# A change to a kernel

A Trainium2 kernel in raw Bass. Each change is traced through the code before it is run; then its result is given, and at the end why.

## The inputs

From the reference program:

~~~python
kernel_name = 'mk_adaln_d2_jaxref_r8_4572e6'
~~~

The reference program's inputs, by name, type and shape:

~~~text
L0_attn_x: float32 [2, 1024, 128]
L0_attn_W_r: float32 [128, 128]
L0_attn_b_r: float32 [128]
L0_attn_W_k: float32 [128, 128]
L0_attn_b_k: float32 [128]
L0_attn_W_v: float32 [128, 128]
L0_attn_b_v: float32 [128]
L0_attn_W_td: float32 [128, 128]
L0_attn_b_td: float32 [128]
L0_attn_global_decay: float32 [128]
L0_ffn_wqkv: float32 [2, 128, 1536]
L0_ffn_q_scale: float32 [2, 64]
L0_ffn_k_scale: float32 [2, 64]
L0_ffn_wo: float32 [2, 512, 128]
L0_ffn_ln_g: float32 [2, 128]
L0_ffn_ln_b: float32 [2, 128]
L0_ffn_w1: float32 [2, 128, 682]
L0_ffn_b1: float32 [2, 682]
L0_ffn_w2: float32 [2, 341, 128]
L0_ffn_b2: float32 [2, 128]
L0_c: float32 [2, 128]
L0_wmod: float32 [128, 768]
L1_attn_nu_log: float32 [64]
L1_attn_theta_log: float32 [64]
L1_attn_gamma_log: float32 [64]
L1_attn_B_re: float32 [64, 128]
L1_attn_B_im: float32 [64, 128]
L1_attn_C_re: float32 [128, 64]
L1_attn_C_im: float32 [128, 64]
L1_attn_D: float32 [128, 128]
L1_ffn_router_w: float32 [8, 128]
L1_ffn_router_bias: float32 [8]
L1_ffn_sw1: float32 [128, 256]
L1_ffn_sw3: float32 [128, 256]
L1_ffn_sw2: float32 [256, 128]
L1_ffn_ew1: float32 [8, 128, 128]
L1_ffn_ew2: float32 [8, 128, 128]
L1_c: float32 [2, 128]
L1_wmod: float32 [128, 768]
~~~

## The kernel

This version passes the check below. Parts that the changes do not touch are left out, as marked.

~~~python
from contextlib import ExitStack
import numpy as np
import concourse.bass as bass
from concourse import mybir
F32 = mybir.dt.float32
BF16 = mybir.dt.bfloat16
I32 = mybir.dt.int32
ALU = mybir.AluOpType
ACT = mybir.ActivationFunctionType
AX = mybir.AxisListType
P = 128
B, T = 2, 1024
NTOK = B * T
NT = NTOK // P
GW = 512
NG = NTOK // GW
GPB = NG // B
TPG = GW // P
LAYERS = 2
H, DH = 8, 64
W = 64
INNER = H * DH
# ... lines 23 to 25 left out
SEQ = 16
NCH = T // SEQ
PASSES = 4
EPS = 1e-5
# ... lines 30 to 36 left out
SA, CA, GA, SB, CB, GB = range(6)
class Steps:
    def __init__(self, eng, sem):
        self.eng, self.sem, self.base, self.n = eng, sem, 0, 0
    def did(self, ins):
        ins.then_inc(self.sem, 1)
        self.n += 1
    def sync(self):
        self.eng.wait_ge(self.sem, self.base + self.n)
    def one(self, ins):
        self.did(ins)
        self.sync()
    def enter(self, i, per):
        self.start, self.per = self.base + self.n, per
        self.base, self.n = self.start + i * per, 0
    def leave(self, times):
        assert self.n == self.per, (self.n, self.per)
        self.base, self.n = self.start + times * self.per, 0
def program(nc, a, out):
    with ExitStack() as ctx:
        def sb(name, shape, dt=F32):
            return ctx.enter_context(nc.sbuf_tensor(name, shape, dt))
# ... lines 59 to 68 left out
        wqkv = sb("wqkv", [P, 3 * INNER])
# ... lines 70 to 78 left out
        before = sb("before", [P, NE, NE])
# ... lines 80 to 82 left out
        half = sb("half", [P, 16])
        mod = sb("mod", [P, 2, 6, 2])
# ... lines 85 to 90 left out
        x_cm = sb("x_cm", [P, NTOK])
        z = sb("z", [P, NTOK])
        hsA = sb("hsA", [P, NTOK])
# ... lines 94 to 96 left out
        ek, gek, ekv, sab, sbb, _, rsg = (big[:, i, :] for i in range(7))
        oT = big[:, 0:4, :]
        hsM = big[:, 4, :]
        ew1 = big[:, 6, 0:NE * P].rearrange("p (e n) -> p e n", e=NE)
        ew2 = big[:, 6, NE * P:].rearrange("p (e n) -> p e n", e=NE)
        tcos = big[:, 5, T:]
# ... lines 103 to 112 stand in the diff
        rb = sb("rb", [P, 2 * INNER])
        qkn = sb("qkn", [P, 2 * INNER])
        ssq = sb("ssq", [P, 16])
# ... lines 116 to 123 left out
        ph = vAB[:, :, :, :].rearrange("p k u n -> p (k u n)").rearrange("p (j b c) -> p j b c", j=SEQ, b=B)
        cur = z[:, :].rearrange("p (j b c) -> p j b c", j=SEQ, b=B)
        sums = sb("sums", [P, 2, H])
        orc = sb("orc", [P, H])
        osb = sb("osb", [P, INNER])
        gel = sb("gel", [P, 2, GW])
        hg = sb("hg", [P, 3, GW])
        vst = sb("vst", [P, B, NCH])
        cend = sb("cend", [P, B, NCH])
# ... lines 133 to 138 stand in the diff
        psO = ps("psO", [P, 2, GW])
# ... lines 140 to 146 stand in the diff
            dve dve_b act_own pool_own fallback fallback_b rope_ready tabs_phase tabs_ready z_ready hsA_ready
            k_mm q_mm sq_k sq_q ssq_k ssq_q rope_k rope_q sum_k sum_q ssq_max rn_ready q_ready k_ready
            v_fill v_evac qT_fill qT_evac kT_fill kT_evac pT_fill pT_evac oT_fill oT_evac
            s_done negmax p_ready pv_done va_up0 va_up1 va_low0 va_low1 o_norm
# ... lines 151 to 156 left out
        def gsl(g):
            return slice(g * GW, (g + 1) * GW)
        def bof(g):
            return g // GPB
        def ln_no(stage, g):
            return stage * NG + g
# ... lines 163 to 187 left out
        def by_chunk(row, g):
            return row[:, gsl(g)].rearrange("p (c j) -> p c j", j=SEQ)
        def of_group(steps, g, first):
            at = first + g % GPB * (NCH // GPB)
            return steps[:, :, bof(g), at:at + NCH // GPB].rearrange("p j c -> p c j")
        def tile(i):
            return slice(i * P, (i + 1) * P)
        LEAD = 3
        def has(i):
            return 0 <= i < NT
# ... lines 198 to 219 left out
        def _(sp):
            xr = a["x"].rearrange("b t d -> (b t) d").rearrange("(n p) d -> p n d", p=P)
            for g in range(NG):
                sp.dma_start(xt[:, g * TPG:(g + 1) * TPG, :], xr[:, g * TPG:(g + 1) * TPG, :]).then_inc(s[f"ld_x{g}"], 16)
                if g == 0:
                    sp.dma_start(wmod[:, 0, :], a["wmod"][:, 0, :]).then_inc(s["ld_wm0"], 16)
            sp.dma_start(wrkv[:, :, :], a["wrkv"]).then_inc(s["ld_wr"], 16)
            sp.dma_start(identb[:, :], a["identb"]).then_inc(s["ld_wa"], 16)
            sp.dma_start(ropeb[:, :, :, :], a["rope"]).then_inc(s["ld_wa"], 16)
            sp.dma_start(masks[:, :, :, :], a["masks"]).then_inc(s["ld_wa"], 16)
            sp.dma_start(qks[:, :, :, :], a["qks"].to_broadcast([P, 2, 2, DH])).then_inc(s["ld_wa"], 16)
            sp.dma_start(wmod[:, 1, :], a["wmod"][:, 1, :]).then_inc(s["ld_wm1"], 16)
            sp.dma_start(tvec, a["tvec"].to_broadcast([P, T])).then_inc(s["ld_lru"], 16)
            sp.dma_start(wlru[:, :, :], a["wlru"]).then_inc(s["ld_lru"], 16)
            def v_halves(l, i):
                n, u = l * NT + i, i % 2
                sp.wait_ge(s["v_evac"], n + 1)
                sp.dma_start(vA[0:64, u, :], vB[0:64, u, :]).then_inc(s[f"va_low{u}"], 16)
                if has(i + 1):
# ... lines 239 to 244 stand in the diff
                sp.dma_start(wqkv[:, :], a["wqkv"][l]).then_inc(s["ld_wq"], 16)
                if l:
                    sp.wait_ge(s["z_ready"], NG * l)
                sp.dma_start(wo[:, :, :], a["wo"][l].rearrange("(c p) n -> p c n", p=P)).then_inc(s["ld_wl"], 16)
                sp.dma_start(w1[:, :], a["w1"][l]).then_inc(s["ld_wl"], 16)
                sp.dma_start(w2[:, 0:2, :], a["w2"][l, 0:256, :].rearrange("(c p) n -> p c n", p=P)).then_inc(s["ld_wl"], 16)
                sp.dma_start(w2[0:HID - 256, 2, :], a["w2"][l, 256:HID, :]).then_inc(s["ld_wl"], 16)
                if l == 0:
                    for dst, name in ((wsh[:, :, :], "wsh"), (wsh2[:, :, :], "wsh2"), (wrt[:, :], "wrt"),
                                      (before[:, :, :], "before")):
                        sp.dma_start(dst, a[name]).then_inc(s["ld_moe"], 16)
                    sp.dma_start(rbias[:, :], a["rbias"].to_broadcast([P, NE])).then_inc(s["ld_moe"], 16)
# ... lines 257 to 262 stand in the diff
            for g in range(NG):
                sp.wait_ge(s["out_ready"], TPG * (g + 1))
                sp.dma_start(outr[:, g * TPG:(g + 1) * TPG, :], big[:, 4, gsl(g)].rearrange("p (n d) -> p n d", n=TPG)).then_inc(s["st_out"], 16)
            sp.wait_ge(s["st_out"], 16 * NG)
        @block.scalar
        def _(act):
            act.dma_start(ident[:, :], a["ident"]).then_inc(s["ld_c"], 16)
            act.dma_start(vec[:, :], a["vec"]).then_inc(s["ld_c"], 16)
            own = Steps(act, s["act_own"])
            act.wait_ge(s["ld_c"], 32)
            act.activation(silc[:, :], vec[:, V_C:V_C + 4], ACT.Silu).then_inc(s["silu_c"], 1)
            def ln_norm(n, src=None):
                act.wait_ge(s["ln_rstd"], n + 1)
                if n >= 2:
# ... lines 277 to 284 stand in the diff
            def mixer_norm(g):
                ln_norm(ln_no(0, g), xt[:, g * TPG:(g + 1) * TPG, :])
            def mixer_x(g):
                act.wait_ge(s["xT_fill"], g + 1)
                act.activation(x_cm[:, gsl(g)], psT0[:, :], ACT.Copy).then_inc(s["xT_evac"], 1)
            def load_table(function):
                act.activation(sc[:, 9:10], half[:, 0:1], function).then_inc(s["table"], 1)
            def mixer_out(g):
                if g == 0:
                    act.wait_ge(s["mod_fin"], 1)
# ... lines 295 to 299 left out
            act.wait_ge(s["init"], 2)
            load_table(ACT.Exp)
            mixer_out(0)
            for g in range(NG):
                act.wait_ge(s["kv_mm"], 2 * g + 1)
                own.one(act.activation(ek[:, gsl(g)], psS[:, g % 2, :], ACT.Exp, bias=vec[:, V_BK:V_BK + 1]))
                if g == 0:
                    act.wait_ge(s["sc_ready"], 1)
                act.activation(ek[:, gsl(g)], ek[:, gsl(g)], ACT.Identity, bias=0.0, scale=sc[:, 1:2]).then_inc(s["ek_ready"], 1)
                act.wait_ge(s["ek_ready"], g + 1)
                act.activation(gek[:, gsl(g)], ek[:, gsl(g)], ACT.Identity, bias=sc[:, 3:4], scale=sc[:, 2:3]).then_inc(s["gek_ready"], 1)
# ... lines 311 to 315 left out
            for g in range(NG):
                act.wait_ge(s["r_mm"], g + 1)
                own.one(act.activation(rsg[:, gsl(g)], psQK[:, g % 2, :], ACT.Sigmoid, bias=vec[:, V_BR:V_BR + 1]))
                act.activation(rsg[:, gsl(g)], rsg[:, gsl(g)], ACT.Copy, scale=20.0).then_inc(s["r_ready"], 1)
            act.wait_ge(s["mod_mm"], 2)
            act.activation(modr[:, :], psO[:, 1, 0:12], ACT.Copy).then_inc(s["mod_raw"], 1)
            act.wait_ge(s["table"], 1)
            load_table(ACT.Exp)
            def squares_k(n):
                act.wait_ge(s["rope_k"], 2 * n + 2)
                if n:
                    act.wait_ge(s["ssq_k"], n)
                act.activation(sq[:, INNER:], psQK[:, 1, :], ACT.Square).then_inc(s["sq_k"], 1)
            def squares_q(n):
                act.wait_ge(s["rope_q"], 2 * n + 2)
                if n:
                    act.wait_ge(s["ssq_q"], n)
                act.activation(sq[:, 0:INNER], psQK[:, 0, :], ACT.Square).then_inc(s["sq_q"], 1)
# ... lines 334 to 345 stand in the diff
                act.wait_ge(s["v_fill"], n + 1)
                u = n % 2
                if n >= 2:
                    act.wait_ge(s[f"va_low{u}"], 16 * lows(n - 2))
                    act.wait_ge(s[f"va_up{u}"], 16 * ups(n - 2))
                elif n == 0:
                    act.wait_ge(s["x_mixed"], NG)
                act.activation(vB[:, u, :], psO[:, 1, :], ACT.Copy).then_inc(s["v_evac"], 1)
            def p_turned(n, hb):
                act.wait_ge(s["pT_fill"], 2 * n + hb + 1)
                act.activation(pT[:, 4 * hb:4 * hb + 4, :], four((psT0, psT1)[hb]), ACT.Copy).then_inc(s["pT_evac"], 1)
# ... lines 357 to 364 left out
            def o_turned(n):
                act.wait_ge(s["oT_fill"], n + 1)
                act.activation(oT[:, :, tile(n % NT)], four(psO[:, 0, :]), ACT.Copy).then_inc(s["oT_evac"], 1)
            def exps(n, hb):
                act.wait_ge(s["negmax"], 2 * n + hb + 1)
# ... lines 370 to 378 left out
            def attention(l, i):
                n = l * NT + i
                if has(i):
                    p_turned(n, 0)
                    p_turned(n, 1)
                if i == NT - 1:
                    ln_norm(ln_no(2 + l, 0))
                    mlp_ln_out(l, 0)
                    act.wait_ge(s["table"], GELU_AFTER[l])
# ... lines 388 to 406 stand in the diff
            def mlp_gelus(l, g):
                for j, (o, m) in enumerate(HCH):
                    if j == 1 and g + 1 < NG:
                        ln_norm(ln_no(2 + l, g + 1))
                    elif j and g == NG - 1 and l + 1 == LAYERS:
                        ln_norm(late_ln(0, j - 1))
# ... lines 413 to 417 left out
                    act.activation(gel[0:m, k % 2, :], psS[0:m, k % 2, :], ACT.Gelu, bias=vec[0:m, c:c + 1]).then_inc(s["gelu_done"], 1)
            for l in range(LAYERS):
                for i in range(-LEAD, NT):
                    attention(l, i)
                for g in range(NG):
# ... lines 423 to 426 left out
                    if l and g == 1:
                        act.wait_ge(s["tabs_phase"], 1)
                        act.activation(tcos, tcos, ACT.Sin, scale=TWO_PI).then_inc(s["tabs_ready"], 1)
                        act.activation(tsin[:, :], tsin[:, :], ACT.Sin, scale=sc[:, 8:9]).then_inc(s["tabs_ready"], 1)
                        act.wait_ge(s["table"], 5)
# ... lines 432 to 434 left out
                if l == 0:
                    act.wait_ge(s["table"], 3)
# ... lines 437 to 448 left out
            act.wait_ge(s["mod_fin"], 2)
# ... lines 450 to 462 left out
            act.activation(sq[:, 0:P], psQK[:, 1, 0:P], ACT.Sigmoid).then_inc(s["sig_done"], 1)
            for k in range(3, 2 * NG):
                shared_silu(k)
            act.wait_ge(s["table"], 6)
            load_table(ACT.Gelu)
            for g in range(NG):
                for e in range(NE):
# ... lines 470 to 475 left out
                    act.activation(gel[:, k % 2, :], psQK[:, k % 2, :], ACT.Gelu).then_inc(s["eh_act"], 1)
        @block.gpsimd
        def _(pool):
# ... lines 479 to 493 stand in the diff
                    src = ropeb[:, :, c, :]
                    scl = qks[:, l, c // 2, :]
                    if c % 2 == 0:
                        i = pool.tensor_tensor(dst, src, scl.unsqueeze(1).to_broadcast([P, 8, DH]), ALU.mult)
                    else:
                        r = scl.rearrange("p (a d) -> p a d", a=2)[:, ::-1, :]
                        i = pool.tensor_tensor(dst.rearrange("p n (a d) -> p n a d", a=2),
                                               src.rearrange("p n (a d) -> p n a d", a=2),
# ... lines 502 to 509 left out
            pool.tensor_scalar(sc[:, 3:4], sc[:, 1:2], 1e-6, 0.0, ALU.mult, ALU.add).then_inc(s["sc_ready"], 1)
# ... lines 511 to 519 left out
            def quotient(g):
                c = gsl(g)
                pool.wait_ge(s["rcp_ready"], g + 1)
                pool.tensor_tensor(ekv[:, c], ekv[:, c], gek[:, c], ALU.mult).then_inc(s["quot_ready"], 1)
            def current(g):
                pool.wait_ge(s["quot_ready"], g + 1)
                pool.wait_ge(s["r_ready"], g + 1)
                pool.tensor_tensor(of_group(cur, g, 0), by_chunk(ekv, g), by_chunk(rsg, g), ALU.mult).then_inc(s["cur_ready"], 1)
            for g in range(NG):
                pool.wait_ge(s["gek_ready"], g + 1)
                pool.wait_ge(s["sb_ready"], g + 1)
                pool.tensor_tensor(gek[:, gsl(g)], gek[:, gsl(g)], sbb[:, gsl(g)], ALU.add).then_inc(s["den_ready"], 1)
# ... lines 532 to 584 left out
                ts(wcs[:, 1, :], wlru[:, 3, :], c(11), 0.0, ALU.mult, ALU.add)
            pool.wait_ge(s["r_ready"], NG)
            pool.wait_ge(s["cur_ready"], NG - 1)
# ... lines 588 to 594 stand in the diff
            def rope_sum(n, part):
                r = slice(part * INNER, (part + 1) * INNER)
                o = (ra_q, ra_k)[part][n % 2]
                name = "qk"[part]
                pool.wait_ge(s["rope_" + name], 2 * n + 2)
                pool.tensor_tensor(o, o, rb[:, r], ALU.add).then_inc(s["sum_" + name], 1)
            def norms(n):
# ... lines 602 to 605 left out
                pool.tensor_tensor(rn[:, :], ssq[:, :], half[:, :], ALU.pow).then_inc(s["rn_ready"], 1)
            def k_normed(n):
# ... lines 608 to 611 left out
                pool.tensor_tensor(heads(qkn[:, INNER:]), heads(ra_k[n % 2]), rn[:, 8:16].unsqueeze(2).to_broadcast([P, H, DH]),
                                   ALU.mult).then_inc(s["k_ready"], 1)
            def attention(l, i):
                n = l * NT + i
                if has(i + 2):
# ... lines 617 to 624 stand in the diff
            for l in range(LAYERS):
                for i in range(-LEAD, NT):
                    attention(l, i)
# ... lines 628 to 630 left out
                ln_rstd(ln_no(2 + l, 0))
# ... lines 632 to 649 left out
            def lru_sine(g):
# ... lines 651 to 654 left out
                pool.tensor_tensor(lru_sin[g % 2], z[:, gsl(g)], tsin[:, t], ALU.mult).then_inc(s["lru_m2"], 1)
# ... lines 656 to 666 left out
            ln_rstd(late_ln(1, 2))
            ln_rstd(late_ln(1, 3))
            pool.wait_ge(s["pairs_ready"], 2)
            own.one(pool.tensor_tensor(big4, big4, before[:, :, :].unsqueeze(1).to_broadcast(sh4), ALU.mult))
            pool.tensor_tensor(big4, big4, big5, ALU.add).then_inc(s["better_ready"], 1)
        @block.vector
# ... lines 673 to 688 stand in the diff
                dve.wait_ge(s[f"ld_x{g}"], 16)
                ln_stats(ln_no(0, g), xt[:, g * TPG:(g + 1) * TPG, :])
            mixer_stats(0)
            mixer_stats(1)
            dve.wait_ge(s["ld_c"], 32)
            def modulation(k, bank):
                dve.wait_ge(s[("mod_mm", "mod_raw")[k]], 1)
# ... lines 696 to 703 left out
                dve.tensor_copy(zero[:, 0:1], mod[:, k, 0, 0:1]).then_inc(s["mod_fin"], 1)
            modulation(0, psQK[:, 0, :])
            def ln(n):
                dve.wait_ge(s["ln_t1"], n - NG + 1)
                ln_stats(n, stat_bank(n))
# ... lines 709 to 730 left out
            def at(j):
                return ph[:, j - 1, :, 1:NCH + 1] if j else ph[:, SEQ - 1, :, 0:NCH]
            both = [own, Steps(dve, s["dve_b"])]
            both[1].did(dve.memset(vst[:, 1, :], 0.0))
            def membrane_pass(steps):
                for j in range(SEQ):
                    for b in range(B):
                        steps[b].sync()
                        steps[b].did(dve.scalar_tensor_tensor(out=vst[:, b, :], in0=at(j)[:, b, :], scalar=-0.3,
                                                              in1=cur[:, j, b, :], op0=ALU.mult, op1=ALU.add))
                    for b in range(B):
                        steps[b].sync()
                        steps[b].did(dve.scalar_tensor_tensor(out=at(j + 1)[:, b, :], in0=at(j)[:, b, :], scalar=-1.0,
                                                              in1=vst[:, b, :], op0=ALU.is_lt, op1=ALU.subtract))
# ... lines 745 to 754 left out
            def checked_pass(steps):
                one = steps[0].one
                one(dve.tensor_copy(cend[:, :, :], at(0)))
                membrane_pass(steps)
                for st in steps:
                    st.sync()
                one(dve.tensor_tensor(cend[:, :, :], cend[:, :, :], at(0), ALU.not_equal))
                one(dve.tensor_reduce(cnt[:, 0:1], cend[:, :, :], AX.XY, ALU.add))
                one(dve.transpose(cntT[:, :], cnt[:, :]))
                for q in range(4):
                    steps[0].did(dve.tensor_reduce(cntf[0:1, q:q + 1], cntT[32 * q:32 * q + 1, :], AX.X, ALU.add))
                steps[0].sync()
# ... lines 767 to 774 stand in the diff
                changed = checked_pass(again)
                with dve.If(changed != 0):
                    with dve.Fori(0, NCH) as k:
                        for st in again:
                            st.enter(k, 2 * SEQ)
                        membrane_pass(again)
# ... lines 781 to 799 stand in the diff
                w = GW - (g % GPB == GPB - 1)
                dve.tensor_copy(dst[64:128, o + 1:o + 1 + w], src[64:128, o:o + w]).then_inc(s[name], 1)
            def heads(x):
                return x.rearrange("p (h d) -> p h d", h=H)
            def rope_products(n, part):
                name = "qk"[part]
                dve.wait_ge(s[name + "_mm"], n + 1)
                if n >= 2:
                    dve.wait_ge(s[name + "_ready"], n - 1)
                if n:
                    dve.wait_ge(s["sum_" + name], n)
                r = slice(part * INNER, (part + 1) * INNER)
                o = (ra_q, ra_k)[part][n % 2]
                at8 = n % (NT // B)
                dve.tensor_tensor(heads(o), heads(psQK[:, part, :]),
                                  rope[:, at8, 2 * part, :].unsqueeze(1).to_broadcast([P, H, DH]),
                                  ALU.mult).then_inc(s["rope_" + name], 1)
                dve.tensor_tensor(rb[:, r].rearrange("p (h a d) -> p h a d", h=H, a=2),
                                  psQK[:, part, :].rearrange("p (h a d) -> p h a d", h=H, a=2)[:, :, ::-1, :],
                                  rope[:, at8, 2 * part + 1, :].rearrange("p (a d) -> p a d", a=2).unsqueeze(1)
                                  .to_broadcast([P, H, 2, DH // 2]), ALU.mult).then_inc(s["rope_" + name], 1)
            def sum_squares(n, part):
                name = "qk"[part]
                dve.wait_ge(s["sq_" + name], n + 1)
                if n:
                    dve.wait_ge(s["rn_ready"], n)
                dve.tensor_reduce(ssq[:, 8 * part:8 * part + 8], heads(sq[:, part * INNER:(part + 1) * INNER]),
                                  AX.X, ALU.add).then_inc(s["ssq_" + name], 1)
# ... lines 828 to 831 left out
            def q_normed(n):
                dve.wait_ge(s["rn_ready"], n + 1)
                dve.wait_ge(s["sum_q"], n + 1)
                if n:
                    dve.wait_ge(s["qT_fill"], n)
                dve.tensor_tensor(heads(qkn[:, 0:INNER]), heads(ra_q[n % 2]), rn[:, 0:8].unsqueeze(2).to_broadcast([P, H, DH]),
                                  ALU.mult).then_inc(s["q_ready"], 1)
            def negmax(n, hb):
                dve.wait_ge(s["s_done"], 2 * n + hb + 1)
                dve.tensor_reduce(nmx[:, 4 * hb:4 * hb + 4], psS[:, hb, :].rearrange("p (h k) -> p h k", h=4),
                                  AX.X, ALU.max, negate=True).then_inc(s["negmax"], 1)
            def o_scaled(n):
                dve.wait_ge(s["pv_done"], n + 1)
                own.one(dve.reciprocal(orc[:, :], sums[:, n % 2, :]))
                if n:
                    dve.wait_ge(s["oT_fill"], n)
                dve.tensor_tensor(osb[:, :].rearrange("p (c e d) -> p c e d", c=4, e=2),
# ... lines 849 to 873 stand in the diff
                dve.tensor_tensor(z[:, gsl(g)], z[:, gsl(g)], psQK[:, 0, :], ALU.add).then_inc(s["zmid"], 1)
                dve.wait_ge(s["zmid"], n + 1)
                shifted(hsM, z, g, "hsM_ready")
            def residual(l, g):
                n = l * NG + g
                dve.wait_ge(s["w2_done"], n + 1)
                dve.scalar_tensor_tensor(out=z[:, gsl(g)], in0=w2_bank(l, g), scalar=vec[:, V_B2 + l:V_B2 + l + 1],
# ... lines 881 to 887 stand in the diff
                                             in1=x_cm[:, gsl(g)], op0=ALU.mult, op1=ALU.add).then_inc(s["x_mixed"], 1)
# ... lines 889 to 902 stand in the diff
                    mid(l, 0)
                if has(i):
                    o_scaled(n)
                if i >= NT - 2:
                    mid(l, i - NT + 3)
                if has(i + 3) and i > -LEAD:
                    sum_squares(n + 3, 1)
                    sum_squares(n + 3, 0)
# ... lines 911 to 920 stand in the diff
                def gated(g, j):
                    o, m = HCH[j]
                    n = l * NG + g
# ... lines 924 to 955 left out
            dve.wait_ge(s["x_mixed"], 2 * NG)
            dve.wait_ge(s["mod_fin"], 2)
            def lru_products(g):
# ... lines 959 to 967 left out
                dve.tensor_tensor(lru_half[g % 2], psO[:, 0, :], tsin[:, t], ALU.mult).then_inc(s["bu_half"], 1)
            def lru_scan(g):
# ... lines 970 to 972 left out
                dve.tensor_tensor_scan(z[:, gsl(g)], sc[:, 7:8].to_broadcast([P, GW]), lru_in[g % 2],
                                       0.0 if g % GPB == 0 else z[:, last:last + 1], ALU.mult, ALU.add).then_inc(s["lru_g"], 1)
# ... lines 975 to 1045 left out
            for g in range(NG):
# ... lines 1047 to 1064 left out
                i.then_inc(s["out_ready"], TPG)
        @block.tensor
        def _(pe):
            mm = pe.matmul
# ... lines 1069 to 1072 left out
            def ln_t1(n, src):
                if n > 2 * NG:
                    pe.wait_ge(s["ln_norm"], TPG * stat_before(n))
                four(stat_flat(n), lambda k: src[:, k * P:(k + 1) * P]).then_inc(s["ln_t1"], 1)
            def ln_t2(n):
                pe.wait_ge(s["ln_norm"], TPG * (n + 1))
                if n:
                    pe.wait_ge(s["ln_out"], out_before(n))
                four(out_bank(n), lambda k: lnx[:, n % 2, k, :]).then_inc(s["ln_t2"], 1)
            pe.wait_ge(s["ld_c"], 32)
            def mixer_turn(g):
# ... lines 1084 to 1086 left out
                four(psT0, lambda k: xt[:, g * TPG + k, :]).then_inc(s["xT_fill"], 1)
            def receptance(g):
                if g >= 2:
                    pe.wait_ge(s["r_ready"], g - 1)
                pe.wait_ge(s["mod_fin"], 1)
                mm(psQK[:, g % 2, :], wrkv[:, 0, :], hsA[:, gsl(g)], start=True, stop=True).then_inc(s["r_mm"], 1)
# ... lines 1093 to 1096 left out
            pe.wait_ge(s["silu_c"], 1)
            def modulation(k, bank):
# ... lines 1099 to 1102 left out
                i.then_inc(s["mod_mm"], 1)
# ... lines 1104 to 1108 left out
            for g in range(NG):
                pe.wait_ge(s["ln_out"], ln_no(0, g) + 1)
                if g >= 2:
                    pe.wait_ge(s["ek_ready"], g - 1)
                mm(psS[:, g % 2, :], wrkv[:, 1, :], hsA[:, gsl(g)], start=True, stop=True).then_inc(s["kv_mm"], 1)
                if g >= 2:
                    pe.wait_ge(s["num_ready"], g - 1)
                mm(psO[:, g % 2, :], wrkv[:, 2, :], hsA[:, gsl(g)], start=True, stop=True).then_inc(s["kv_mm"], 1)
                if g + 1 < NG:
                    mixer_turn(g + 1)
                    ln_t2(ln_no(0, g + 1))
            for g in range(NG):
# ... lines 1121 to 1170 stand in the diff
                    pe.wait_ge(s["pT_evac"], 2 * (n - 2) + 2)
                elif i == 1:
                    pe.wait_ge(s["kT_evac"], n)
                    pe.wait_ge(s["qT_evac"], n)
# ... lines 1175 to 1180 stand in the diff
                n = l * NT + i
                for hb in range(2):
                    pe.wait_ge(s["p_ready"], 8 * n + 4 * hb + 4)
                    pe.wait_ge(s[("qT_evac", "kT_evac")[hb]], min(n + 2, (l + 1) * NT))
                    four((psT0, psT1)[hb], lambda k: prob[:, 4 * hb + k, :]).then_inc(s["pT_fill"], 1)
# ... lines 1186 to 1209 left out
            def weigh_v(l, i):
# ... lines 1211 to 1217 left out
                if l and i == 0:
                    pe.wait_ge(s["z_ready"], NG * l)
                elif i == 0:
                    pe.wait_ge(s["ln_out"], ln_no(1, NG - 1) + 1)
# ... lines 1222 to 1226 left out
            def turn_o(l, i):
                n = l * NT + i
                pe.wait_ge(s["o_norm"], n + 1)
                four(psO[:, 0, :], lambda k: osb[:, k * P:(k + 1) * P]).then_inc(s["oT_fill"], 1)
            def out_proj(l, g):
                if g:
                    pe.wait_ge(s["zmid"], l * NG + g)
                for c in range(4):
                    i = mm(psQK[:, 0, :], wo[:, c, :], oT[:, c, gsl(g)], start=(c == 0), stop=(c == 3))
                i.then_inc(s["wo_done"], 1)
            def turn(l, g):
                pe.wait_ge(s["hsM_ready"], 2 * (l * NG + g + 1))
                ln_t1(ln_no(2 + l, g), hsM[:, gsl(g)])
# ... lines 1240 to 1246 stand in the diff
                    pe.wait_ge(s["rope_q"], 2 * NT * (l + 1))
                    pe.wait_ge(s["sq_q"], NT * (l + 1))
                    out_proj(l, 0)
# ... lines 1250 to 1253 left out
                if has(i):
                    turn_p(l, i)
                if has(i + 1):
# ... lines 1257 to 1271 stand in the diff
                if i == NT - 1:
                    ln_t2(ln_no(2 + l, 0))
                if i >= NT - 2:
                    out_proj(l, i - NT + 3)
                if has(i):
                    turn_o(l, i)
            def late_t1(kind, g):
                if kind == 0:
                    pe.wait_ge(s["x_mixed"], NG + g + 1)
# ... lines 1281 to 1283 left out
            for l in range(LAYERS):
                n = l * NT
                if l:
                    pe.wait_ge(s["ln_out"], ln_no(1 + l, NG - 1) + 1)
                    pe.wait_ge(s["gelu_done"], 3 * NG * l)
                    pe.wait_ge(s["hg_done"], 3 * NG * l)
                    pe.wait_ge(s["z_ready"], NG * l - 1)
# ... lines 1291 to 1294 left out
                for g in range(NG):
                    n = l * NG + g
                    if g == NG - 1 and l + 1 < LAYERS:
                        pe.wait_ge(s["ld_wq"], 16 * (l + 2))
                        pe.wait_ge(s["zmid"], n + 1)
                        pe.wait_ge(s["z_ready"], n - 1)
                        proj_qk(l + 1, 0)
                    pe.wait_ge(s["ln_out"], ln_no(2 + l, g) + 1)
                    for j, (o, m) in enumerate(HCH):
# ... lines 1304 to 1311 left out
                        mm(psO[0:m, k % 2, :], w1[:, o:o + m], hn[:, g % 2, :], start=True, stop=True).then_inc(s["a_mm"], 1)
# ... lines 1313 to 1316 left out
                    if n:
                        pe.wait_ge(s["z_ready"], n)
                    if g == NG - 2 and l + 1 < LAYERS:
                        pe.wait_ge(s["ln_norm"], TPG * (ln_no(2 + l, NG - 1) + 1))
# ... lines 1321 to 1474 left out
    before = np.broadcast_to((np.arange(NE)[None, :] < np.arange(NE)[:, None]).astype(np.float32), (P, NE, NE))
# ... lines 1476 to 1526 left out
~~~

## The check

Each version is built for the chip and then run in the instruction-level simulator with its race detector on. The run must end, and the outputs must be finite and agree with the reference within bounds. A version can fail by a data race, a semaphore race, a deadlock, NaN or inf, wrong values, a read of memory that it has not written, or a refusal by the build. The simulator fills memory that was never written with NaN and refuses most reads of bytes that still belong to an earlier tile.

## Change 1, to the kernel above

~~~diff
--- before.py
+++ after.py
@@ -103,10 +103,10 @@
         tsin = sb("tsin", [P, T])
         lnx = sb("lnx", [P, 2, TPG, P])
         st6 = sb("st6", [P, TPG, 6])
-        mv = sb("mv", [P, 2, TPG, 2])
-        nmean = sb("nmean", [P, 2, TPG])
-        nmr = sb("nmr", [P, 2, TPG])
-        rst = sb("rst", [P, 2, TPG])
+        mv = sb("mv", [P, 4, TPG, 2])
+        nmean = sb("nmean", [P, 4, TPG])
+        nmr = sb("nmr", [P, 4, TPG])
+        rst = sb("rst", [P, 4, TPG])
         hn = sb("hn", [P, 2, GW])
         sq = sb("sq", [P, 2 * INNER])
         ra = sb("ra", [P, 4 * INNER])
@@ -133,6 +133,7 @@
         cnt = sb("cnt", [P, 32])
         cntT = sb("cntT", [P, 32])
         cnti = sb("cnti", [1, 8], I32)
+        ones = sb("ones", [P, 1])
         cntf = sb("cntf", [1, 8])
         psQK = ps("psQK", [P, 2, GW])
         psS = ps("psS", [P, 2, GW])
@@ -140,7 +141,7 @@
         psT0 = ps("psT0", [P, GW])
         psT1 = ps("psT1", [P, GW])
         names = """ld_x0 ld_x1 ld_x2 ld_x3 ld_wm0 ld_wm1 ld_ew ld_c ld_wr ld_wa ld_wq ld_wl ld_lru ld_moe ld_out st_out
-            init table edges mod_raw silu_c mod_mm mod_fin sc_ready
+            init table edges mod_raw cnt_ready cnt_sum renewed spk hsA_dma1 hsA_dma2 hsA_dma3 silu_c mod_mm mod_fin sc_ready
             ln_t1 ln_var ln_rstd ln_norm ln_t2 ln_out
             xT_fill xT_evac
             kv_mm num_ready ek_ready gek_ready ekv_ready sb_ready den_ready r_mm r_ready rcp_ready quot_ready cur_ready x_mixed
@@ -239,6 +240,14 @@
                     if n:
                         sp.wait_ge(s["pv_done"], n)
                     sp.dma_start(vA[64:128, 1 - u, :], vB[64:128, u, :]).then_inc(s[f"va_up{u}"], 16)
+            def stack_in(l, g):
+                if l == 0:
+                    sp.wait_ge(s["ln_out"], ln_no(1, g) + 1)
+                else:
+                    sp.wait_ge(s["z_ready"], g + 1)
+                o, w = g * GW, GW - (g % GPB == GPB - 1)
+                sp.dma_start(hsA[0:64, o:o + GW], z[0:64, o:o + GW]).then_inc(s[f"hsA_dma{g}"], 16)
+                sp.dma_start(hsA[64:128, o + 1:o + 1 + w], z[64:128, o:o + w]).then_inc(s[f"hsA_dma{g}"], 16)
             for l in range(LAYERS):
                 if l:
                     sp.wait_ge(s["v_fill"], NT * l)
@@ -257,6 +266,8 @@
                     sp.wait_ge(s["x_mixed"], NG)
                     sp.dma_start(ew1, a["ew1"]).then_inc(s["ld_ew"], 16)
                     sp.dma_start(ew2, a["ew2"]).then_inc(s["ld_ew"], 16)
+                for g in ((1, 2, 3) if l == 0 else (3,)):
+                    stack_in(l, g)
                 for i in range(NT):
                     v_halves(l, i)
             outr = out.rearrange("b t d -> (b t) d").rearrange("(n p) d -> p n d", p=P)
@@ -277,8 +288,8 @@
                     act.wait_ge(s["ln_t2"], n - 1)
                 src = stat_bank(n) if src is None else src
                 for k in range(TPG):
-                    act.activation(lnx[:, n % 2, k, :], src[:, k, :], ACT.Identity, bias=nmr[:, n % 2, k:k + 1],
-                                   scale=rst[:, n % 2, k:k + 1]).then_inc(s["ln_norm"], 1)
+                    act.activation(lnx[:, n % 2, k, :], src[:, k, :], ACT.Identity, bias=nmr[:, n % 4, k:k + 1],
+                                   scale=rst[:, n % 4, k:k + 1]).then_inc(s["ln_norm"], 1)
             def ln_out(n, dst, scale, bias):
                 act.wait_ge(s["ln_t2"], n + 1)
                 act.activation(dst, out_bank(n), ACT.Identity, bias=bias, scale=scale).then_inc(s["ln_out"], 1)
@@ -334,12 +345,14 @@
             def stack_out(g):
                 b = bof(g)
                 ln_out(ln_no(1, g), z[:, gsl(g)], mod[:, 0, CB, b:b + 1], mod[:, 0, SB, b:b + 1])
-            for g in range(NG - 1):
-                ln_norm(ln_no(1, g))
-                stack_out(g)
-                if g == 1:
-                    squares_k(0)
-                    squares_q(0)
+            ln_norm(ln_no(1, 0))
+            stack_out(0)
+            ln_norm(ln_no(1, 1))
+            ln_norm(ln_no(1, 2))
+            stack_out(1)
+            squares_k(0)
+            squares_q(0)
+            ln_norm(ln_no(1, 3))
             def four(bank):
                 return bank.rearrange("p (c t) -> p c t", c=4)
             def v_copy(n):
@@ -388,19 +401,23 @@
                     load_table(ACT.Gelu)
                 if n == 2 - LEAD:
                     stack_out(NG - 1)
-                    v_copy(0)
                 if has(i + 3) and i > -LEAD:
                     squares_k(n + 3)
-                    squares_q(n + 3)
+                    if n == 1 - LEAD:
+                        stack_out(NG - 2)
+                    if i != 2 - LEAD:
+                        squares_q(n + 3)
+                if n == 1 - LEAD:
+                    v_copy(0)
                 if has(i + 1):
                     exps(n + 1, 0)
                     exps(n + 1, 1)
+                if i == 2 - LEAD:
+                    squares_q(n + 3)
                 if has(i + 2):
                     q_turned(n + 2)
                     k_turned(n + 2)
-                    if n == 1 - LEAD:
-                        ln_norm(ln_no(1, NG - 1))
-                    else:
+                    if n != 1 - LEAD:
                         v_copy(n + 2)
                 if has(i):
                     o_turned(n)
@@ -479,15 +496,16 @@
             own = Steps(pool, s["pool_own"])
             pool.memset(half[:, :], -0.5).then_inc(s["init"], 1)
             pool.memset(kT2[:, :, :, :], 0.0).then_inc(s["init"], 1)
-            pool.wait_ge(s["init"], 2)
+            pool.memset(ones[:, :], 1.0).then_inc(s["init"], 1)
+            pool.wait_ge(s["init"], 3)
             def copy(dst, src):
                 return pool.tensor_scalar(dst, src, 1.0, 0.0, ALU.mult, ALU.add)
             def ln_rstd(n):
                 pool.wait_ge(s["ln_var"], n + 1)
-                if n >= 2:
-                    pool.wait_ge(s["ln_norm"], TPG * (n - 1))
-                own.one(pool.tensor_tensor(rst[:, n % 2, :], mv[:, n % 2, :, 1], half[:, 0:TPG], ALU.pow))
-                pool.tensor_tensor(nmr[:, n % 2, :], nmean[:, n % 2, :], rst[:, n % 2, :], ALU.mult).then_inc(s["ln_rstd"], 1)
+                if n >= 4:
+                    pool.wait_ge(s["ln_norm"], TPG * (n - 3))
+                own.one(pool.tensor_tensor(rst[:, n % 4, :], mv[:, n % 4, :, 1], half[:, 0:TPG], ALU.pow))
+                pool.tensor_tensor(nmr[:, n % 4, :], nmean[:, n % 4, :], rst[:, n % 4, :], ALU.mult).then_inc(s["ln_rstd"], 1)
             def rope_tables(l):
                 for c in range(4):
                     dst = rope[:, :, c, :]
@@ -588,7 +606,18 @@
             for k, edge in enumerate((hsA[64:128, T:T + 1], hsA[64:128, 0:1], hsM[64:128, T:T + 1], hsM[64:128, 0:1])):
                 pool.memset(edge, 0.0).then_inc(s["edges"], 1)
                 pool.wait_ge(s["edges"], k + 1)
-            for g in range(NG - 1):
+            pool.wait_ge(s["cnt_ready"], 1)
+            for g in (2, 3):
+                pool.tensor_scalar(by_chunk(ekv, g), of_group(ph, g, 1), -1.0, mod[:, 0, GA, bof(g):bof(g) + 1],
+                                   ALU.is_lt, ALU.mult).then_inc(s["spk"], 1)
+            def add_spikes(g):
+                pool.wait_ge(s["spk"], g - 1)
+                pool.wait_ge(s["x_mixed"], g)
+                pool.tensor_tensor(x_cm[:, gsl(g)], x_cm[:, gsl(g)], ekv[:, gsl(g)], ALU.add).then_inc(s["x_mixed"], 1)
+            add_spikes(2)
+            ln_rstd(ln_no(1, 0))
+            add_spikes(3)
+            for g in range(1, NG):
                 ln_rstd(ln_no(1, g))
             def heads(x):
                 return x.rearrange("p (h d) -> p h d", h=H)
@@ -617,8 +646,6 @@
                     norms(n + 2)
                     pool.wait_ge(s["q_ready"], n + 3)
                     k_normed(n + 2)
-                if n == 1 - LEAD:
-                    ln_rstd(ln_no(1, NG - 1))
                 if has(i + 3):
                     rope_sum(n + 3, 1)
                     rope_sum(n + 3, 0)
@@ -673,16 +700,16 @@
         def _(dve):
             own = Steps(dve, s["dve"])
             def ln_stats(n, src):
-                if n >= 2:
-                    dve.wait_ge(s["ln_norm"], TPG * (n - 1))
+                if n >= 4:
+                    dve.wait_ge(s["ln_norm"], TPG * (n - 3))
                 for k in range(TPG):
                     own.did(dve.bn_stats(st6[:, k, :], src[:, k, :]))
                 own.sync()
                 for k in range(TPG):
-                    own.did(dve.bn_aggr(mv[:, n % 2, k, :], st6[:, k, :]))
+                    own.did(dve.bn_aggr(mv[:, n % 4, k, :], st6[:, k, :]))
                 own.sync()
-                own.did(dve.tensor_scalar(nmean[:, n % 2, :], mv[:, n % 2, :, 0], -1.0, None, ALU.mult))
-                dve.tensor_scalar(mv[:, n % 2, :, 1], mv[:, n % 2, :, 1], EPS, None, ALU.add).then_inc(s["ln_var"], 1)
+                own.did(dve.tensor_scalar(nmean[:, n % 4, :], mv[:, n % 4, :, 0], -1.0, None, ALU.mult))
+                dve.tensor_scalar(mv[:, n % 4, :, 1], mv[:, n % 4, :, 1], EPS, None, ALU.add).then_inc(s["ln_var"], 1)
             own.one(dve.memset(ph[:, :, :, :], 0.0))
             own.one(dve.memset(cnt[:, :], 0.0))
             def mixer_stats(g):
@@ -767,8 +794,24 @@
                 one(dve.tensor_reduce(cntf[0:1, 4:5], cntf[0:1, 0:4], AX.X, ALU.add))
                 one(dve.tensor_copy(cnti[0:1, 0:1], cntf[0:1, 4:5]))
                 return dve.value_load(cnti[0:1, 0:1], min_val=0, max_val=P * B * NCH)
-            changed = checked_pass(both)
+            own.one(dve.tensor_copy(cend[:, :, :], at(0)))
+            membrane_pass(both)
+            for st in both:
+                st.sync()
+            own.one(dve.tensor_tensor(cend[:, :, :], cend[:, :, :], at(0), ALU.not_equal))
+            dve.tensor_reduce(cnt[:, 0:1], cend[:, :, :], AX.XY, ALU.add).then_inc(s["cnt_ready"], 1)
+            def threshold(steps, g):
+                steps.did(dve.tensor_scalar(by_chunk(ekv, g), of_group(ph, g, 1), -1.0, mod[:, 0, GA, bof(g):bof(g) + 1],
+                                            ALU.is_lt, ALU.mult))
+            threshold(own, 0)
+            dve.wait_ge(s["cnt_sum"], 1)
+            own.one(dve.tensor_copy(cnti[0:1, 0:1], psT1[0:1, 0:1]))
+            threshold(own, 1)
+            changed = dve.value_load(cnti[0:1, 0:1], min_val=0, max_val=P * B * NCH)
             with dve.If(changed != 0):
+                dve.wait_ge(s["cnt_ready"], 1)
+                dve.wait_ge(s["spk"], 2)
+                own.sync()
                 again = [Steps(dve, s["fallback"]), Steps(dve, s["fallback_b"])]
                 for b in range(B):
                     again[b].did(dve.memset(vst[:, b, :], 0.0))
@@ -781,19 +824,18 @@
                     for st in again:
                         st.leave(NCH)
                         st.sync()
+                renewed = Steps(dve, s["renewed"])
+                for g in range(NG):
+                    threshold(renewed, g)
+                renewed.sync()
             def add_spikes(g):
-                b = bof(g)
-                own.one(dve.tensor_scalar(by_chunk(ekv, g), of_group(ph, g, 1), -1.0, mod[:, 0, GA, b:b + 1],
-                                          ALU.is_lt, ALU.mult))
                 dve.wait_ge(s["xT_evac"], g + 1)
                 dve.tensor_tensor(x_cm[:, gsl(g)], x_cm[:, gsl(g)], ekv[:, gsl(g)], ALU.add).then_inc(s["x_mixed"], 1)
+            own.sync()
             add_spikes(0)
             add_spikes(1)
-            ln(ln_no(1, 0))
-            add_spikes(2)
-            ln(ln_no(1, 1))
-            add_spikes(3)
-            dve.wait_ge(s["x_mixed"], NG)
+            for g in range(NG):
+                ln(ln_no(1, g))
             def shifted(dst, src, g, name):
                 o = g * GW
                 dve.tensor_copy(dst[0:64, o:o + GW], src[0:64, o:o + GW]).then_inc(s[name], 1)
@@ -849,25 +891,19 @@
                                   psO[:, 0, :].rearrange("p (c e d) -> p c e d", c=4, e=2),
                                   orc[:, :].rearrange("p (e c) -> p c e", e=2).unsqueeze(3).to_broadcast([P, 4, 2, DH]),
                                   ALU.mult).then_inc(s["o_norm"], 1)
-            def stack_in(g):
-                dve.wait_ge(s["ln_out"], ln_no(1, g) + 1)
-                shifted(hsA, z, g, "hsA_ready")
             def qk_first(n):
                 rope_products(n, 1)
                 rope_products(n, 0)
-                if n == 0:
-                    stack_in(1)
                 sum_squares(n, 1)
                 sum_squares(n, 0)
                 clamped(n)
-            stack_in(0)
-            ln(ln_no(1, 2))
+            dve.wait_ge(s["ln_out"], ln_no(1, 0) + 1)
+            shifted(hsA, z, 0, "hsA_ready")
             dve.wait_ge(s["rope_ready"], 4)
             qk_first(0)
-            ln(ln_no(1, 3))
             rope_products(1, 1)
+            rope_products(1, 0)
             q_normed(0)
-            rope_products(1, 0)
             def mid(l, g):
                 n = l * NG + g
                 dve.wait_ge(s["wo_done"], n + 1)
@@ -881,7 +917,8 @@
                                          in1=z[:, gsl(g)], op0=ALU.add, op1=ALU.add).then_inc(s["z_ready"], 1)
                 dve.wait_ge(s["z_ready"], n + 1)
                 if l + 1 < LAYERS:
-                    shifted(hsA, z, g, "hsA_ready")
+                    if g < NG - 1:
+                        shifted(hsA, z, g, "hsA_ready")
                 else:
                     b = bof(g)
                     dve.scalar_tensor_tensor(out=x_cm[:, gsl(g)], in0=z[:, gsl(g)], scalar=mod[:, 0, GB, b:b + 1],
@@ -889,14 +926,23 @@
             def attention(l, i):
                 n = l * NT + i
                 early = i == 1 - LEAD
-                if has(i + 3) and i > -LEAD and not early:
+                if i == 2 - LEAD:
+                    rope_products(n + 3, 1)
+                    negmax(n + 1, 0)
+                    negmax(n + 1, 1)
+                    if l:
+                        q_normed(n + 2)
+                    rope_products(n + 3, 0)
+                    if l == 0:
+                        q_normed(n + 2)
+                elif has(i + 3) and i > -LEAD and not early:
                     rope_products(n + 3, 1)
                     rope_products(n + 3, 0)
-                if has(i + 2) and not early:
+                if has(i + 2) and i > 2 - LEAD:
                     q_normed(n + 2)
                 if i == NT - 2:
                     ln(ln_no(2 + l, 0))
-                if has(i + 1):
+                if has(i + 1) and i > 2 - LEAD:
                     negmax(n + 1, 0)
                     negmax(n + 1, 1)
                 if i == NT - 3:
@@ -911,10 +957,6 @@
                     clamped(n + 3)
                 if early and l:
                     residual(l - 1, NG - 1)
-                elif early:
-                    stack_in(2)
-                elif n == 2 - LEAD:
-                    stack_in(3)
             for l in range(LAYERS):
                 for i in range(-LEAD, NT):
                     attention(l, i)
@@ -1121,50 +1163,65 @@
                 receptance(g)
             pe.wait_ge(s["num_ready"], NG)
             modulation(1, psO[:, 1, :])
+            def stacked(l, i):
+                g = i // TPG
+                if l == 0 and g or g == NG - 1:
+                    pe.wait_ge(s[f"hsA_dma{g}"], 32 * (l + 1))
+                else:
+                    pe.wait_ge(s["hsA_ready"], 2 * (l + g + 1))
+            def proj_part(l, i, part):
+                n = l * NT + i
+                name = "qk"[part]
+                stacked(l, i)
+                if n:
+                    pe.wait_ge(s["rope_" + name], 2 * n)
+                    pe.wait_ge(s["sq_" + name], n)
+                mm(psQK[:, part, :], hsA[:, tile(i)], wqkv[:, part * INNER:(part + 1) * INNER], start=True,
+                   stop=True).then_inc(s[name + "_mm"], 1)
             def proj_qk(l, i):
-                n = l * NT + i
-                pe.wait_ge(s["hsA_ready"], 2 * (l * NG + i // TPG + 1))
-                for part in (1, 0):
-                    name = "qk"[part]
-                    if n:
-                        pe.wait_ge(s["rope_" + name], 2 * n)
-                        pe.wait_ge(s["sq_" + name], n)
-                    mm(psQK[:, part, :], hsA[:, tile(i)], wqkv[:, part * INNER:(part + 1) * INNER], start=True,
-                       stop=True).then_inc(s[name + "_mm"], 1)
+                proj_part(l, i, 1)
+                proj_part(l, i, 0)
             def keep_clock(times, bank):
                 for _ in range(times):
                     mm(bank, identb[:, :], masks[:, 1, 0, :].unsqueeze(1).to_broadcast([P, 4, P]), start=True, stop=True)
             pe.wait_ge(s["xT_evac"], NG)
             pe.wait_ge(s["r_ready"], NG)
             pe.wait_ge(s["ld_wa"], 64)
-            pe.wait_ge(s["dve_b"], 1 + 2 * SEQ * (PASSES - 1) + SEQ + 8)
+            pe.wait_ge(s["dve_b"], 1 + 2 * SEQ * (PASSES - 1) + SEQ)
             keep_clock(12, psO[:, 0, :])
+            pe.wait_ge(s["init"], 3)
+            pe.wait_ge(s["mod_raw"], 1)
+            pe.wait_ge(s["cnt_ready"], 1)
+            mm(psT1[0:1, 0:1], cnt[:, 0:1], ones[:, :], start=True, stop=True).then_inc(s["cnt_sum"], 1)
+            keep_clock(10, psO[:, 0, :])
             def stack_t1(g):
                 pe.wait_ge(s["x_mixed"], g + 1)
                 four(stat_flat(ln_no(1, g)), lambda k: x_cm[:, g * GW + k * P:g * GW + (k + 1) * P]).then_inc(s["ln_t1"], 1)
             stack_t1(0)
             stack_t1(1)
+            keep_clock(2, psT1[:, :])
+            stack_t1(2)
+            keep_clock(8, psT1[:, :])
+            stack_t1(3)
+            ln_t2(ln_no(1, 0))
             keep_clock(4, psT1[:, :])
-            stack_t1(2)
-            keep_clock(2, psT1[:, :])
-            ln_t2(ln_no(1, 0))
-            stack_t1(3)
             pe.wait_ge(s["ld_wq"], 16)
             pe.wait_ge(s["edges"], 4)
-            proj_qk(0, 0)
+            proj_part(0, 0, 1)
             ln_t2(ln_no(1, 1))
+            proj_part(0, 0, 0)
+            ln_t2(ln_no(1, 2))
             proj_qk(0, 1)
-            ln_t2(ln_no(1, 2))
             keep_clock(4, psT1[:, :])
             def proj_v(l, i):
                 n = l * NT + i
-                pe.wait_ge(s["hsA_ready"], 2 * (l * NG + i // TPG + 1))
+                stacked(l, i)
                 if n:
                     pe.wait_ge(s["v_evac"], n)
                 else:
                     pe.wait_ge(s["ln_norm"], TPG * (ln_no(1, NG - 1) + 1))
                 mm(psO[:, 1, :], hsA[:, tile(i)], wqkv[:, 2 * INNER:3 * INNER], start=True, stop=True).then_inc(s["v_fill"], 1)
-            def turn_qk(l, i):
+            def turn_qk(l, i, between=None):
                 n = l * NT + i
                 pe.wait_ge(s["q_ready"], n + 1)
                 if i >= 2:
@@ -1175,6 +1232,8 @@
                 elif n == 0:
                     pe.wait_ge(s["ln_norm"], TPG * (ln_no(1, 2) + 1))
                 four(psT0, lambda k: qkn[:, k * P:(k + 1) * P]).then_inc(s["qT_fill"], 1)
+                if between is not None:
+                    between()
                 pe.wait_ge(s["k_ready"], n + 1)
                 four(psT1, lambda k: qkn[:, INNER + k * P:INNER + (k + 1) * P]).then_inc(s["kT_fill"], 1)
             def turn_p(l, i):
@@ -1240,7 +1299,7 @@
             def attention(l, i):
                 n = l * NT + i
                 early = i == 1 - LEAD
-                if has(i + 3) and i > -LEAD and not early:
+                if has(i + 3) and i > -LEAD and not early and n != 2 - LEAD:
                     proj_qk(l, i + 3)
                 if i == NT - 3:
                     pe.wait_ge(s["ld_wl"], 16 * 4 * (l + 1))
@@ -1257,15 +1316,14 @@
                     scores(l, i + 1)
                 if has(i):
                     weigh_v(l, i)
-                if n == 2 - LEAD:
+                if n == 1 - LEAD:
+                    proj_v(0, 0)
+                    proj_part(0, 2, 1)
+                    turn_qk(0, 0, lambda: proj_part(0, 2, 0))
                     ln_t2(ln_no(1, NG - 1))
-                    proj_v(0, 0)
-                    turn_qk(0, 1)
-                    proj_v(0, 1)
                 elif early:
                     turn_qk(l, 0)
-                    if l:
-                        proj_v(l, 0)
+                    proj_v(l, 0)
                 elif has(i + 2):
                     proj_v(l, i + 2)
                     turn_qk(l, i + 2)
~~~

### Trace

**1. Hunks.**
- `mv`, `nmean`, `nmr`, `rst` go from 2 to 4 slots. `ones` and semaphores `cnt_ready cnt_sum renewed spk hsA_dma1..3` are new.
- SP gains `stack_in`: groups 1–3 in layer 0, group 3 in layer 1.
- ACT statistics index `n % 4`. Its norms, `stack_out`, squares, exps and `v_copy(0)` are reordered.
- Pool gains `memset(ones)`, thresholds and spike adds for groups 2 and 3, and all four `ln_rstd` before attention.
- DVE hands the count to PE, thresholds groups 0 and 1, re-thresholds in the fallback, and reorders i = -1.
- PE gains `stacked`, `proj_part`, the count matmul and a new start order.

**2. Four statistic slots.** Stats n=7 uses slot 3 and waits for `ln_norm >= TPG*(7-3)=16`, so norm 3, the last reader of the slot, is finished. `ln_rstd(7)` has the same wait. `st6` is still reused only after `own.sync()`. For n=4, `ln_norm >= 4` covers norm 0. The slots are safe.

**3. Count.** PE waits for `init >= 3` (`ones`) and `cnt_ready >= 1` (`cnt`), then writes `psT1[0:1, 0:1]` with K=128, M=1, N=1 in fp32. Integer sums are small and exact. `DVE` waits for `cnt_sum`, then copies to `cnti` under `own.one` before `value_load`. Can PE overwrite psT1 first? The next ten clock matmuls use psO; psT1 is touched only after `stack_t1(1)`, behind `x_mixed >= 2`, which DVE signals after that copy. The changed `dve_b` threshold is 1+96+16=113. If three full passes precede the checked one, the final value is 1+4*32=129, so it is reachable.

**4. Spikes.** Pool reads `ph` after `cnt_ready`, which DVE raises after both membrane chains sync. `ekv` groups 2 and 3 were last read to form `cur`, which the membrane passes consumed. Pool then waits for `spk >= 1` and `spk >= 2` before its adds; GPSIMD cores need such a wait, as the Trainium skill's GPSIMD Engine Reference states, and it is there. Both inputs are SBUF fp32, legal for Pool.
Does Pool read `x_cm` groups 2 and 3 before ACT filled them? It has no `xT_evac` wait. It waits for `x_mixed >= 2`; DVE gave that after `cnt_sum`, and PE issued that matmul after `pe.wait_ge(s["xT_evac"], NG)`. That chain orders the read.

**5. Fallback.** DVE waits for `spk >= 2` and `own.sync()` before rewriting `ph`. It rewrites all `ekv` groups and syncs `renewed`. Pool adds only after DVE's later two `x_mixed` increments. Stale spikes cannot be added.

**6. `x_mixed` with two writers.** DVE makes 1 and 2; Pool waits for 2 and makes 3, waits for 3 and makes 4. DVE's layer 1 increments follow `ln(7)`, whose `ln_t1` came after PE saw 4. No increment can take another's place. The removed DVE wait for NG is covered in the same way. `init >= 2` on ACT now has a third increment behind it, but Pool issues these from one queue in order, and `half` is the first; `den_ready` has the same form, with one increment per group. The skill's PSUM page calls the GpSimd queue strict FIFO. Since the cores may skew, completion is joined over all eight, and core k handles its share of instruction N before N+1; the third completion therefore cannot precede the first.

**7. PSUM banks.** The bank helpers are left out. Printed waits indicate their use: `turn_qk` waits for norm (1,2) before psT0, `proj_v` for norm (1,3) before psO 1, and `weigh_v` for the last `ln_out` before psO 0. This fits output bank psO 0. Could `keep_clock(4, psT1)` after `ln_t2(4)` hit an output bank? The old code ran the same clock matmuls directly after `ln_t2(6)` with no wait, and turned k into psT1 after `ln_t2(7)` with only `k_ready`; the printed lines show no conflict, though group 4's bank itself is unseen.

**8. Start chain.** PE: t1 0–3, `ln_t2(4)`, k0 projection, `ln_t2(5)`, q0, `ln_t2(6)`, tile 1. ACT: norm 4, out 4, norm 5, norm 6 (needs `ln_t2 >= 5`), out 5 (needs 6), squares 0, norm 7 (needs 6). k0 needs `hsA_ready >= 2`, which DVE gives after out 4. `ln_t2(6)` needs out 5, already reachable. Pool's `ln_rstd(4)` before `add_spikes(3)` needs only t1(0) and stats 4. No cycle.

**9. i = -2.** PE `proj_v(0,0)` needs norm 7; k2 needs `rope_k >= 4`, `sq_k >= 2`; ACT does `squares_k(1)`, out 6, `squares_q(1)`, `v_copy(0)`. q2 between the turns needs `sq_q >= 2`, given before `q_turned(0)`. Then `ln_t2(7)` has out 6 behind it. Pool norms 0, then k 0 after `q_ready >= 1`, then sum 1. This proceeds.

**10. i = -1.** Layer 0: DVE ropes k2 (`k_mm` is 3), negmax 0 (PE scores 0 first), ropes q2, q_normed 1 (`rn_ready >= 2`, its squares summed at i=-2). ACT: out 7, squares_k 2, exps 0, squares_q 2, q/k turned 1, v_copy 1. PE: scores 0, v1, turn 1. No item waits on a later one. Layer 1: PE projects tile 18 first, needing squares 17 from i=-2; then scores 16, negmax 16, q_normed 17, rope q18, squares_q 18. Also sound. At i=0, DVE resumes q_normed 2 and negmax 1, so none is skipped or repeated.

**11. hsA by DMA.** Group 1 writes upper columns 513..1023, group 2 1025..1536, group 3 1537..2047; Pool's edges are 0 and 1024. Tile 4 needs column 512 from DVE group 0, already waited for at tile 0; column 1536 is waited for at tile 8. Each group has its own semaphore, with both DMAs awaited in full: 32, then 64 for group 3. This meets the full-increment rule on the skill's DMA page. Layer 1 `hsA_ready` values are 4, 6, 8; DVE makes 2+6=8. SP waits for `ln_out` or `z_ready` before reading `z`, and `mid` overwrites groups 1–3 only after PE consumed these tiles. Layer 1's group 3 write follows `v_fill >= 16`. SP's wait for out 7 does not depend on `v_halves`: ACT first needs those copies at n=2.

**12. v over ph.** `v_copy(0)` is earlier but keeps `act.wait_ge(s["x_mixed"], NG)`, after Pool's last `ph` read. Growth is about 164 bytes per partition, and seven semaphores are added.

**13. Weighing.** No printed line yields a fault. The riskiest access is Pool's read of `x_cm` for groups 2 and 3, closed by PE's `xT_evac >= NG` wait ahead of `cnt_sum`. The hidden bank helpers leave some doubt. The forecast is that the version will pass.

Verdict before the run: it passes the check (chance of passing: 79 in 100).

### Result

The version passed the check. It also gave the right result on a Trainium2 chip.

## Why change 1 passed

A near version failed with a data race:

~~~text
PsumBankConflict: PSUM bank conflict (core 0): PE WRITE(psO) and the earlier Activation READ(psO) both use PSUM bank 5, partitions 0-31, and nothing orders them: the earlier instruction is Activation instruction #49 and engine PE is only synchronized with Activation instructions through #48.
Prior Instruction I-318 : ACT Activation wait:S[mod_mm]>=2 out=[dt.float32@modr_set:[[12, 128], [1, 12]]] in=[dt.float32@psO_set+512:[[1024, 128], [1, 12]], 0, 1, 0] func=ActivationFunctionType.Copy  update:S[mod_raw]++1
[cut]
~~~

From that version to this one:

~~~diff
--- before.py
+++ after.py
@@ -1191,4 +1191,5 @@
             keep_clock(12, psO[:, 0, :])
             pe.wait_ge(s["init"], 3)
+            pe.wait_ge(s["mod_raw"], 1)
             pe.wait_ge(s["cnt_ready"], 1)
             mm(psT1[0:1, 0:1], cnt[:, 0:1], ones[:, :], start=True, stop=True).then_inc(s["cnt_sum"], 1)
~~~

The delicate place is PSUM bank 5, the second bank of `psO`. ACT reads it with `act.activation(modr[:, :], psO[:, 1, 0:12], ACT.Copy)`, and PE must not write it before that copy ends.

In the kernel before the change, PE ran `ln_t2(ln_no(1, 0))` before `stack_t1(3)`. That call waits for `ln_norm >= 20`. ACT reaches norm 4 after the `modr` copy in its FIFO queue, so the copy was covered. The change moves `stack_t1(3)` ahead of `ln_t2(ln_no(1, 0))`. Its own wait is only for `x_mixed`, and of the PE waits printed before it, `r_ready` reaches furthest into ACT's queue, to the copy just before the `modr` copy.

The new `pe.wait_ge(s["mod_raw"], 1)` restores the order directly: the copy itself increments `mod_raw`, and every later PE write follows the wait. The near version lacks only this line. Its message names the ACT copy as #49, with PE synchronized only through #48, and a PE write to bank 5.

The writer's identity is cut. It is likely `stack_t1(3)`: `proj_v` waits for norm (1,3) before writing `psO[:, 1, :]`, which suggests that norm reads its statistics there, but the bank helper is left out.

The deciding rule is the PSUM page's: two engines' accesses to one bank and quadrant must be ordered by semaphore. The message applies it.

The trace in hindsight. The forecast was right, but the trace never examined the risk that mattered. Step 7 listed bank evidence, including `psO 1`, without asking whether the `modr` copy was finished, and never used the `mod_raw` wait. Step 13 named the `x_cm` read as riskiest instead.

Step 7 is false where the old code "turned k into psT1 after `ln_t2(7)` with only `k_ready`": for n=1 `turn_qk` also waited for `q_ready >= 2`, `kT_evac >= 1` and `qT_evac >= 1`. Step 4 overstates the GPSIMD page, which asks for such a wait where a different core wrote the partitions read; here the threshold and the add both cover partitions 0 to 127, so each core reads its own.

Steps 7 and 8 leaned on left-out bank and `out_before` helpers. The pass settles the doubt about group 4's bank for the simulator; the chip run showed only a right result.

To carry over. When a PE write to PSUM is moved ahead of a call whose wait also covered another engine's earlier read of that bank, find that read and check that a remaining or new wait still orders it.
